# A change to a kernel

A Trainium2 kernel in raw Bass. Each change is traced through the code before it is run; then its result is given, and at the end why.

## The inputs

The reference program's inputs, by name, type and shape:

~~~text
L0_attn_a_h: float32 [8, 512, 128]
L0_attn_a_Wqvk: float32 [128, 384]
L0_attn_a_Wo: float32 [128, 128]
L0_attn_b_Wq: float32 [128, 128]
L0_attn_b_bq: float32 [128]
L0_attn_b_Wdown: float32 [128, 32]
L0_attn_b_bdown: float32 [32]
L0_attn_b_Wup: float32 [32, 256]
L0_attn_b_bup: float32 [256]
L0_attn_b_Wout: float32 [128, 128]
L0_attn_b_bout: float32 [128]
L0_ffn_gate_w: float32 [128, 24]
L0_ffn_gate_b: float32 [24]
L0_ffn_w1: float32 [24, 128, 512]
L0_ffn_b1: float32 [24, 512]
L0_ffn_w2: float32 [24, 512, 128]
L0_ffn_b2: float32 [24, 128]
~~~

## The kernel

This version passes the check below. Parts that the changes do not touch are left out, as marked.

~~~python
import math
from contextlib import ExitStack
import concourse.bass as bass
from concourse import mybir
F32 = mybir.dt.float32
BF16 = mybir.dt.bfloat16
I32 = mybir.dt.int32
ALU = mybir.AluOpType
ACT = mybir.ActivationFunctionType
AX = mybir.AxisListType
P = 128
D = 128
BATCH, SEQ = 8, 512
TILES = BATCH * SEQ // P
TPB = SEQ // P
H, HD = 16, 8
QUADS = H // 4
UNITS = BATCH * QUADS
STEPS = 10
LAG = 15
AHEAD = 6
SPLIT_AHEAD = 2
PT_SLOTS = 2 * STEPS
QS_RING, KT_RING, V_RING = 4, 4, 12
RING = 2 * TPB
EPS = 1e-5
NEG = -1e30
SLOTS = 6
HEADW = 64
HALF = 64
K48 = SLOTS * HD
LATENT = 32
NE, FF = 24, 512
FC = FF // P
GT = 4
TOKENS = TILES * P
REGION = TOKENS + P
DUMMY = NE * REGION
ROW_W = D + 2
STEP = 8
READ_AT = 4
WEIGHTS_AHEAD = 3
SPIN_TURNED, SPIN_QUERIES, SPIN_EXPS = 2, 2, 18
ROW_TILES = STEP * -(-((2 * TOKENS - NE) // P + NE) // STEP)
GROUPS = TILES // GT
CELLS = GROUPS * NE
HEAD = CELLS - NE - 1
def last_tile_of(g):
    return (2 * (g + 1) * GT * P + NE * (P - 1)) // P - 1
def fetch_at(g):
    return last_tile_of(g) + STEP
def combine_at(g):
    return last_tile_of(g) + 6
def send_at(g):
    return fetch_at(g) + 9
W2_EXPERTS = 6
NOWHERE = 2 * 2 * TOKENS
def hybrid_layer(nc, h, Wqvk, Wo, gate_w, gate_b, w1, w2pack, b1, b2, Wq, bq, Wdown, bdown, Wup, bup, Wout, bout, out):
    ctx = ExitStack()
    with ctx:
        def sb(name, shape, dt=F32):
            return ctx.enter_context(nc.sbuf_tensor(name, shape, dt))
        def ps(name, shape, dt=F32):
            return ctx.enter_context(nc.psum_tensor(name, shape, dt))
        def sem(name):
            return ctx.enter_context(nc.semaphore(name))
        X = sb("X", [P, TILES, D])
        NHALF = sb("NHALF", [P, GT])
        ONE = sb("ONE", [P, 1])
        IDF = sb("IDF", [P, P])
        IDB = sb("IDB", [P, P], BF16)
        LA = sb("LA", [P, 2, P], BF16)
        RA = sb("RA", [P, HALF], BF16)
        LB = sb("LB", [P, 2, P], BF16)
        RB = sb("RB", [P, HALF], BF16)
        WQ = sb("WQ", [D, 3 * D])
        WO = sb("WO", [D, D])
        XN = sb("XN", [P, D])
        ZB = sb("ZB", [P, SEQ], BF16)
        XT = sb("XT", [D, P])
        QK = sb("QK", [P, 2, 2, QUADS, TPB, 4 * HD])
        R1 = sb("R1", [P, 2, D])
        QS = sb("QS", [P, QS_RING, 4 * TPB, HEADW], BF16)
        KS = sb("KS", [P, 2, 4 * TPB, HEADW], BF16)
        QT = sb("QT", [P, 2, 2, TPB, P], BF16)
        QT2 = sb("QT2", [P, 2, 2, TPB, P], BF16)
        KT = sb("KT", [P, KT_RING, 2, TPB, P], BF16)
        V = sb("V", [P, V_RING, H, HD + 1])
        PX = sb("PX", [P, 2, 4, 4])
        NMP = sb("NMP", [P, 2, 2, TPB, 4])
        NM, NMH = NMP[:, :, 0], NMP[:, :, 1]
        PT = sb("PT", [P, PT_SLOTS, SEQ])
        OS = sb("OS", [P, 2, SEQ])
        RS = sb("RS", [P, 4 * TPB])
        WV = sb("WV", [P, TPB, D])
        WVT = sb("WVT", [D, TPB, P])
        XG = sb("XG", [P, 2, GT, 2, ROW_W])
        XGT = sb("XGT", [D, GT, P])
        spent_qk = QK[:, :, :, :, :, :].rearrange("p b i q t c -> p (b i q t c)")
        spent_o = OS[:, :, :].rearrange("p a t -> p (a t)")
        spent_wv = WV[:, :, :].rearrange("p t c -> p (t c)")
        XS = spent_wv[:, 0:2 * D].rearrange("p (a d) -> p a d", a=2)
        XST = spent_wv[:, 2 * D:4 * D].rearrange("p (a t) -> p a t", a=2)
        GW = sb("GW", [D, NE])
        GB = sb("GB", [P, NE])
        ONER = sb("ONER", [1, P])
        UT = sb("UT", [P, P], BF16)
        ONESB = sb("ONESB", [P, P], BF16)
        STAT = sb("STAT", [P, GT, 6])
        MEAN = sb("MEAN", [P, RING, 2])
        RSD = sb("RSD", [P, RING])
        SHIFT = sb("SHIFT", [P, RING])
        STG = sb("STG", [P, GT, 6])
        MEG = sb("MEG", [P, GT, 2])
        RSG = sb("RSG", [P, GT])
        SHG = sb("SHG", [P, GT])
        RSG1 = sb("RSG1", [P, GT])
        IOTA_E = sb("IOTA_E", [P, NE])
        IOTA_J = sb("IOTA_J", [ROW_TILES, 1])
        DEST = sb("DEST", [P, TILES, 2], I32)
        FIRST = sb("FIRST", [P, GT, NE])
        RANKS = sb("RANKS", [P, GT, NE])
        MSK = sb("MSK", [P, GT, NE], BF16)
        TOP = sb("TOP", [P, 2, GT])
        TDIF = sb("TDIF", [P, GT])
        EXPD = sb("EXPD", [P, GT])
        EXP1 = sb("EXP1", [P, GT])
        RUNS = sb("RUNS", [P, GROUPS + 1, NE])
        POS = sb("POS", [P, 2, GT, 2], I32)
        spent_kt = KT[0:ROW_TILES, :, :, :, :].rearrange("p r g t c -> p (r g t c)").bitcast(F32)
        def scratch(at, n):
            return spent_kt[:, at:at + n]
        TK = scratch(0, CELLS + NE)
        TI = spent_kt.bitcast(I32)[:, CELLS + NE:2 * (CELLS + NE)]
        TN, TEND = scratch(2 * (CELLS + NE), CELLS), scratch(3 * CELLS + 2 * NE, CELLS)
        TV, TDV = scratch(4 * CELLS + 2 * NE, CELLS + 1), scratch(5 * CELLS + 3 * NE, CELLS)
        TSUM = scratch(6 * CELLS + 3 * NE, 2 * CELLS)
        DE = sb("DE", [P, CELLS])
        ERB = sb("ERB", [ROW_TILES, 2])
        ERF = sb("ERF", [ROW_TILES, 2])
        EJ = sb("EJ", [1, ROW_TILES], I32)
        RJ = sb("RJ", [1, ROW_TILES], I32)
        B1 = sb("B1", [P, NE * FC])
        W2 = sb("W2", [P, NE, FC * D])
        B2R = sb("B2R", [P, NE * D])
        YB = sb("YB", [P, 2, D])
        XI = sb("XI", [P, STEP, ROW_W])
        XI_I, XG_I = (x.bitcast(I32) for x in (XI[:, :, :], XG[:, :, :, :, :]))
        XIT = sb("XIT", [D, 2, P])
        weights = PT[:, :, :].rearrange("p s t -> p (s t)")
        in_keys = weights[:, 0:STEP * FF]
        W1 = in_keys.rearrange("p (a n) -> p a n", a=STEP)
        HT = QT[:, :, :, :, :].rearrange("p a g s t -> p (a g s t)").bitcast(F32).rearrange("p (a c t) -> p a c t", a=2, c=FC)
        WARM = sb("WARM", [P, 1])
        SETTLE = sb("SETTLE", [P, 1])
        Y = sb("Y", [P, 4, D])
        ahead_of_last = weights[:, 8 * FF:16 * FF].rearrange("p (a k t d) -> p a k t d", a=4, k=2, t=GT)
        of_last = weights[:, 4 * FF:6 * FF].rearrange("p (k t d) -> p k t d", k=2, t=GT)
        def arrived(g):
            return of_last if g == GROUPS - 1 else ahead_of_last[:, g % 4]
        f_w_in = sem("f_w_in")
        f_const = sem("f_const")
        f_empty = [sem(f"f_empty{i}") for i in range(GROUPS // 2)]
        f_refill = sem("f_refill")
        f_stat = sem("f_stat")
        f_var = sem("f_var")
        f_pow = sem("f_pow")
        f_rstd = sem("f_rstd")
        r_stat = sem("r_stat")
        r_var = sem("r_var")
        r_g1 = sem("r_g1")
        r_g2 = sem("r_g2")
        r_pow = sem("r_pow")
        r_rstd = sem("r_rstd")
        r_more = sem("r_more")
        f_eps = sem("f_eps")
        r_eps = sem("r_eps")
        bf_pow = sem("bf_pow")
        br_pow = sem("br_pow")
        r_xg = sem("r_xg")
        r_xg2 = sem("r_xg2")
        r_xadd = sem("r_xadd")
        r_xT = sem("r_xT")
        r_xTc = sem("r_xTc")
        r_lg = sem("r_lg")
        r_link = sem("r_link")
        r_mask = sem("r_mask")
        r_top = sem("r_top")
        r_exp = sem("r_exp")
        r_number = sem("r_number")
        r_rank = sem("r_rank")
        r_pos = sem("r_pos")
        r_gate = sem("r_gate")
        r_scat = [sem(f"r_scat{i}") for i in range(2)]
        e_link = sem("e_link")
        e_flat = sem("e_flat")
        e_turned = sem("e_turned")
        w2_in = sem("w2_in")
        b2_in = sem("b2_in")
        f_biased = sem("f_biased")
        e_settled = sem("e_settled")
        e_tables = sem("e_tables")
        f_load = [sem(f"f_load{i}") for i in range(STEP)]
        f_xiT = sem("f_xiT")
        f_xit = sem("f_xit")
        f_up = sem("f_up")
        f_gelu = sem("f_gelu")
        f_down = sem("f_down")
        f_y = sem("f_y")
        f_ys = [sem(f"f_ys{i}") for i in range(STEP)]
        f_yc = [sem(f"f_yc{g}") for g in range(GROUPS)]
        f_ysum = sem("f_ysum")
        f_done = sem("f_done")
        rows_in = nc.dram_tensor("rows_in", [(NE + 1) * REGION, ROW_W], F32, kind="Internal").ap()
        rows_out = nc.dram_tensor("rows_out", [2 * TOKENS, D], F32, kind="Internal").ap()
        rows_out_v = rows_out.rearrange("(k t p) d -> p k t d", p=P, k=2)
        R_LINKS = 15
        E_HEAD, E_LINKS = 15, 26
        BQ_W = sb("BQ_W", [D, D])
        BQ_B = sb("BQ_B", [1, D])
        BD_W = sb("BD_W", [D, LATENT])
        BD_B = sb("BD_B", [LATENT, 1])
        BU_W = sb("BU_W", [LATENT + 1, 2 * D])
        BO_W = sb("BO_W", [D, D])
        BO_B = sb("BO_B", [1, D])
        LT = sb("LT", [LATENT + 1, 2, P])
        QKR = in_keys[:, 0:16 * D].rearrange("p (a b h d) -> p a b h d", a=RING, b=2, h=H)
        VB = spent_qk[:, 0:8 * D].rearrange("p (a h d) -> p a h d", a=RING, h=H)
        PROD = weights[:, 8 * FF:16 * FF].rearrange("p (a h g d) -> p a h g d", a=2, h=H, g=H)
        ATT = spent_qk[:, 12 * D:16 * D].rearrange("p (a h g) -> p a h g", a=2, h=H)
        AMX = sb("AMX", [P, 2, H])
        spent_qs = QS[:, :, :, :].rearrange("p r t c -> p (r t c)").bitcast(F32)
        PROD2 = [x.rearrange("p (g h d) -> p g h d", g=H, h=H) for x in (weights[:, 16 * FF:20 * FF], spent_qs)]
        ASUM = sb("ASUM", [P, H])
        ARS = sb("ARS", [P, 2, H])
        BWV = spent_o[:, 4 * D:6 * D].rearrange("p (a d) -> p a d", a=2)
        BWVT = spent_o[:, 6 * D:8 * D].rearrange("p (a t) -> p a t", a=2)
        b_w_in = sem("b_w_in")
        b_const = sem("b_const")
        b_xs = sem("b_xs")
        b_xsT = sem("b_xsT")
        b_xst = sem("b_xst")
        b_ql = sem("b_ql")
        b_lat = sem("b_lat")
        b_kv = sem("b_kv")
        b_qk = sem("b_qk")
        b_v = sem("b_v")
        b_prod = sem("b_prod")
        b_att = sem("b_att")
        b_max = sem("b_max")
        b_ex = sem("b_ex")
        b_p2 = sem("b_p2")
        b_red2 = sem("b_red2")
        b_sum = sem("b_sum")
        b_rs = sem("b_rs")
        b_wv = sem("b_wv")
        b_wvT = sem("b_wvT")
        b_wvt = sem("b_wvt")
        b_o = sem("b_o")
        b_x = sem("b_x")
        banks = [ps(f"bank{i}", [P, SEQ]) for i in range(8)]
        psA, psB = banks[0:2], banks[2:4]
        psO, psM = banks[4], banks[5]
        psT = banks[6][:, :].bitcast(BF16).rearrange("p (g s t) -> p g s t", g=2, s=TPB)
        psG = banks[7]
        def choice(at, *shape):
            n = math.prod(shape)
            x = psG[:, at:at + n]
            return x if len(shape) == 1 else x.rearrange("p (a b) -> p a b", a=shape[0])
        LG, CAND = choice(0, GT, NE), choice(9 * NE, GT, NE)
        O1H = [FIRST, choice(13 * NE, GT, NE)]
        TOP2, IDX, POSF = choice(17 * NE, GT), choice(GT * NE, GT), choice(GT * NE, GT, 2)
        psXI, psH, psY = banks[0:2], banks[2:4], banks[4:6]
        psP, psF, psS = banks[0:2], banks[2], banks[4:6]
        EX = [banks[i][:, 0:H * H].rearrange("p (h g) -> p h g", h=H) for i in (3, 6)]
        x_in = [sem(f"x_in{b}") for b in range(BATCH)]
        w_in = sem("w_in")
        const_a = sem("const_a")
        const_ready = sem("const_ready")
        xn_done = sem("xn_done")
        xT_done = sem("xT_done")
        xT_copied = sem("xT_copied")
        qkv_done = sem("qkv_done")
        qk_copied = sem("qk_copied")
        v_copied = sem("v_copied")
        hi_done = sem("hi_done")
        mid_done = sem("mid_done")
        r1_done = sem("r1_done")
        parts_done = sem("parts_done")
        qT_done = sem("qT_done")
        kT_done = sem("kT_done")
        q2T_done = sem("q2T_done")
        qT_copied = sem("qT_copied")
        kT_copied = sem("kT_copied")
        q2T_copied = sem("q2T_copied")
        scoresA_done = sem("scoresA_done")
        max_done = sem("max_done")
        m_hi_done = sem("m_hi_done")
        nm_done = sem("nm_done")
        m_done = sem("m_done")
        scoresB_done = sem("scoresB_done")
        exp_done = sem("exp_done")
        pv_done = sem("pv_done")
        o_copied = sem("o_copied")
        oT_done = sem("oT_done")
        rs_done = sem("rs_done")
        wv_done = sem("wv_done")
        wvT_done = sem("wvT_done")
        wvT_copied = sem("wvT_copied")
        wo_done = sem("wo_done")
        x1_done = sem("x1_done")
        out_sent = sem("out_sent")
        const_v = sem("const_v")
        zeros_in = sem("zeros_in")
        h_v = h.rearrange("b (t p) d -> p (b t) d", p=P)
        out_v = out.rearrange("b (t p) d -> p (b t) d", p=P)
        block = ctx.enter_context(nc.Block())
        def wait(eng, semaphore, n):
            if not isinstance(n, int) or n > 0:
                eng.wait_ge(semaphore, n)
        def exists(T):
            return not isinstance(T, int) or 0 <= T < TILES
        def routed(n):
            return not isinstance(n, int) or 0 <= n < TILES // GT
        STATS_J = {5: 0, 6: 1, 7: 2, 8: 3, 10: 4, 11: 5}
        NORM_J = {13: 0, 14: 1, 17: 2, 18: 3}
        TURN_J, COPY_J, SECOND_J, LOGITS_J, EXP_J, RANKS_J = 20, 21, 22, 23, 35, 36
        TOP_J = {24: 0, 25: 1, 26: 2, 27: 3, 28: 4, 29: 5, 30: 6, 31: 7, 32: 8, 33: 9, 34: 10, 35: 11}
        ROWS_J = {37: 0, 38: 1, 40: 2, 41: 3}
        SENDS = {11: ((0, 0), (0, 1), (1, 0)), 12: ((1, 1), (2, 0)), 13: ((2, 1), (3, 0), (3, 1))}
        LN_J = {2: 0, 4: 1, 5: 2, 6: 3, 8: 4, 10: 5}
        def over_steps(slot):
            for n in range((TPB - AHEAD) * STEPS, (UNITS + 9) * STEPS):
                slot(n, n // STEPS, n % STEPS)
        def unit(u):
            return 0 <= u < UNITS
        def ready(u):
            return min(max(u, 0), UNITS)
        def batches_added(u):
            return min(max((u - 2) // 4, 0), BATCH)
        def routes(n):
            return [(g, n - 40 * g - 60) for g in range(GROUPS) if 0 <= n - 40 * g - 60 < 80]
        def ffn_consts_pool(pool):
# ... lines 344 to 346 left out
            pool.memset(ONER[:, :], 1.0).then_inc(f_const, 1)
            pool.memset(XI[:, :, :], 0.0).then_inc(f_const, 1)
            pool.iota(IOTA_E[:, :], pattern=[[1, NE]], base=0, channel_multiplier=0,
                      allow_small_or_imprecise_dtypes=True).then_inc(f_const, 1)
            pool.iota(IOTA_J[:, :], pattern=[[0, 1]], base=0, channel_multiplier=1,
                      allow_small_or_imprecise_dtypes=True).then_inc(f_const, 1)
            pool.iota(RUNS[:, 0, :], pattern=[[REGION, NE]], base=0, channel_multiplier=0,
                      allow_small_or_imprecise_dtypes=True).then_inc(f_const, 1)
            pool.iota(DEST[:, :, :], pattern=[[P, TILES], [TOKENS, 2]], base=0, channel_multiplier=1).then_inc(f_const, 1)
            pool.wait_ge(f_const, 9)
            pool.affine_select(out=UT[:, :], in_=UT[:, :], compare_op=ALU.is_gt, fill=0.0, base=0,
                               pattern=[[1, P]], channel_multiplier=-1).then_inc(f_const, 1)
            pool.iota(XI_I[:, :, D + 1], pattern=[[0, STEP]], base=NOWHERE, channel_multiplier=0).then_inc(f_const, 1)
            pool.memset(DE[:, NE - 1:CELLS - 1:NE], float(1 - NE)).then_inc(f_const, 1)
            pool.memset(DE[:, CELLS - 1:CELLS], 0.0).then_inc(f_const, 1)
        def empty_rows(sp, ph, c):
            places = rows_in.rearrange("(e r) w -> e r w", r=REGION)
            chunk = P * STEP
            for e in range(0, NE, 6):
                sp.dma_start(places[e:e + 6, c * chunk:(c + 1) * chunk, :].rearrange("e (p a) w -> p e (a w)", p=P),
                             XI[:, :, :].rearrange("p a w -> p (a w)").unsqueeze(1).broadcast_to([P, 6, STEP * ROW_W])
                             ).then_inc(f_empty[c], 16)
            if c == GROUPS // 2 - 1:
                sp.dma_start(places[:, TOKENS:REGION, :].rearrange("e p w -> p e w")[:, 0:NE],
                             XI[:, 0:1, :].broadcast_to([P, NE, ROW_W])).then_inc(f_empty[c], 16)
                if ph == 0:
                    sp.dma_start(rows_in[DUMMY:DUMMY + P, :], XI[:, 0, :]).then_inc(f_empty[c], 16)
        def emptied(eng, ph, c):
            last = c == GROUPS // 2 - 1
            eng.wait_ge(f_empty[c], 16 * ((4 + last) * (ph + 1) + last))
        def ffn_consts_sp(sp):
            sp.dma_start(GW[:, :], gate_w).then_inc(f_w_in, 16)
            sp.dma_start(GB[:, :], gate_b.broadcast_to([P, NE])).then_inc(f_w_in, 16)
            sp.wait_ge(f_const, 13)
            for c in range(GROUPS // 2):
                empty_rows(sp, 0, c)
        def spin(pe, bank, times):
            for i in range(times):
                pe.matmul(bank[:, :], ZB[:, 0:P], ZB[:, :], start=True, stop=True)
        def tiles_at(x, T, count=1):
            return x[:, bass.ds(T, count), :]
        def row_at(x, T):
            return x[:, bass.ds(T, 1), :].rearrange("p a d -> p (a d)")
# ... lines 390 to 411 left out
        def group_deviation(pool, n, par):
            group = slice(par * GT, (par + 1) * GT)
            deviation(pool, n, MEAN[:, group, :], RSD[:, group], SHIFT[:, group], f_var, f_pow, f_rstd)
        def add_eps(dve, n, stats, var_done, done):
            dve.wait_ge(var_done, n + 1)
            dve.tensor_scalar(stats[:, :, 0], stats[:, :, 0], -1.0, None, ALU.mult)
            dve.tensor_scalar(stats[:, :, 1], stats[:, :, 1], EPS, None, ALU.add).then_inc(done, 1)
        def power(pool, n, stats, rsd, shift, eps_done, power_done, done):
            pool.wait_ge(eps_done, n - GROUPS + 1)
            pool.tensor_tensor(rsd, stats[:, :, 1], NHALF[:, :], ALU.pow).then_inc(power_done, 1)
            pool.wait_ge(power_done, n - GROUPS + 1)
            pool.tensor_tensor(shift, stats[:, :, 0], rsd, ALU.mult).then_inc(done, 1)
        def group_power(pool, n, par):
            group = slice(par * GT, (par + 1) * GT)
            power(pool, n, MEAN[:, group, :], RSD[:, group], SHIFT[:, group], f_eps, bf_pow, f_rstd)
        def route_power(pool, n):
            wait(pool, r_xg, n)
            wait(pool, r_xadd, n)
            power(pool, n, MEG, RSG[:, :], SHG[:, :], r_eps, br_pow, r_rstd)
# ... lines 431 to 445 left out
        def route_deviation(pool, n):
            wait(pool, r_xg, n)
            deviation(pool, n, MEG, RSG[:, :], SHG[:, :], r_var, r_pow, r_rstd)
# ... lines 449 to 456 left out
        def route_numbers(pool, n, par, T0):
            wait(pool, r_scat[par], 16 * GT * (n - par))
            pool.tensor_copy(XG_I[:, par, :, :, D + 1], tiles_at(DEST, T0, GT)).then_inc(r_number, 1)
        def route_transpose(pe, n, par):
            pe.wait_ge(r_xg, n + 1)
            wait(pe, r_pos, n)
            for t in range(GT):
                mm = pe.transpose(psG[:, t * P:(t + 1) * P], XG[:, par, t, 0, 0:D], IDF[:, :])
            mm.then_inc(r_xT, 1)
        def route_copy(act, n):
            act.wait_ge(r_xT, n + 1)
            act.activation(XGT[:, :, :], psG[:, :].rearrange("p (t c) -> p t c", t=GT), ACT.Copy).then_inc(r_xTc, 1)
        def route_second(act, n, par):
            act.wait_ge(r_xg, n + 1)
            act.activation(XG[:, par, :, 1, 0:D], XG[:, par, :, 0, 0:D], ACT.Copy).then_inc(r_xg2, 1)
        def route_logits(pe, n):
            pe.wait_ge(r_xTc, n + 1)
            for t in range(GT):
                mm = pe.matmul(psG[:, t * NE:(t + 1) * NE], XGT[:, t, :], GW[:, :], start=True, stop=True)
            mm.then_inc(r_lg, 1)
        def linker(dve, done, base):
            count = [0]
            def link(ins):
                count[0] += 1
                ins.then_inc(done, 1)
                dve.wait_ge(done, base + count[0])
            return link
        def over_e(x):
            return x.unsqueeze(2).broadcast_to([P, GT, NE])
        def over_t(x):
            return x.unsqueeze(1).broadcast_to([P, GT, NE])
# ... lines 488 to 513 left out
        def route_exp(act, n):
            act.wait_ge(r_top, n + 1)
            act.activation(EXPD[:, :], TDIF[:, :], ACT.Exp).then_inc(r_exp, 1)
        def route_ranks(pe, n):
# ... lines 518 to 520 left out
            for b in range(GT):
                mm = pe.matmul(ranks[:, b + 1:GT + 1], ONESB[:, :], MSK[:, b:b + 1, :].broadcast_to([P, GT - b, NE]),
                               start=False, stop=(b == GT - 1), skip_group_check=True)
            mm.then_inc(r_rank, 1)
        def route_rows(dve, n, par, i):
            wait(dve, r_link, R_LINKS * n + 12 + min(i, 3))
# ... lines 527 to 549 left out
        def keep_more(dve, n):
            wait(dve, r_xadd, n)
            dve.wait_ge(r_rstd, n + 1)
            dve.tensor_scalar(RSG1[:, :], RSG[:, :], 1.0, None, ALU.add).then_inc(r_more, 1)
        def keep_scaled(act, n, T0):
            act.wait_ge(r_more, n - GROUPS + 1)
            for t in range(GT):
                a = act.activation(row_at(X, T0 + t), row_at(X, T0 + t), ACT.Identity, scale=RSG1[:, t:t + 1], bias=SHG[:, t:t + 1])
            a.then_inc(r_xadd, 1)
        def route_keep(eng, n, par, T0):
            eng.tensor_tensor(tiles_at(X, T0, GT), tiles_at(X, T0, GT), XG[:, par, :, 0, 0:D], ALU.add).then_inc(r_xadd, 1)
        def route_settle(pool, n):
            pool.wait_ge(r_xg2, n + 1)
            pool.wait_ge(r_pos, n + 1)
            pool.wait_ge(r_gate, n + 1)
            pool.wait_ge(r_number, n + 1)
        def route_send(pool, n, par, rows):
            if rows[0] == (0, 0):
                emptied(pool, n // GROUPS, n % GROUPS // 2)
            for t, k in rows:
                pool.indirect_dma_start(out=rows_in, in_=XG[:, par, t, k, :], in_offset=None,
                                        out_offset=bass.IndirectOffsetOnAxis(ap=POS[:, par, t, k:k + 1], axis=0),
                                        ).then_inc(r_scat[par], 16)
# ... lines 573 to 581 left out
        def cell_places(dve, link, c0, c1):
            n = (c1 - c0) // NE
            link(dve.tensor_tensor(TV[:, c0:c1], TK[:, c0 + NE:c1 + NE], TEND[:, c0:c1], ALU.subtract))
            link(dve.scalar_tensor_tensor(TV[:, c0:c1].rearrange("p (q e) -> p q e", e=NE),
                                          TV[:, c0:c1].rearrange("p (q e) -> p q e", e=NE), float(P),
                                          RUNS[0:ROW_TILES, 0:1, :].broadcast_to([ROW_TILES, n, NE]), ALU.mult, ALU.add))
        def passed_cells(dve, link, c0, c1, total):
            steps = TSUM[:, 0:2 * (c1 - c0)].rearrange("p (a c) -> p a c", a=2)
            link(dve.tensor_tensor(TDV[:, c0:c1], TV[:, c0 + 1:c1 + 1], TV[:, c0:c1], ALU.subtract))
            dve.scalar_tensor_tensor(steps[:, 0], TEND[:, c0:c1], IOTA_J[:, :], DE[0:ROW_TILES, c0:c1], ALU.is_le, ALU.mult)
            link(dve.scalar_tensor_tensor(steps[:, 1], TEND[:, c0:c1], IOTA_J[:, :], TDV[:, c0:c1], ALU.is_le, ALU.mult))
            link(dve.tensor_reduce(total, steps, AX.X, ALU.add))
        def ones_over(n):
            return ONE[0:ROW_TILES, :].broadcast_to([ROW_TILES, n])
# ... lines 596 to 624 left out
        def numbers(eng, name, table, most, count=STEP):
            regs = [eng.alloc_register(f"{name}{u}") for u in range(count)]
            def read(j0):
                eng.load(regs, table[0:1, j0:j0 + count])
                return [eng.snap(r, min_val=0, max_val=most) for r in regs]
            return read
        def read_ahead(eng, name, *tables):
            readers = [[numbers(eng, f"{name}{h}_{i}_", table, most) for i, (table, most) in enumerate(tables)]
                       for h in range(2)]
            def read(c):
                if c < ROW_TILES // STEP:
                    now[c % 2] = [r(STEP * c) for r in readers[c % 2]]
            return read
        def tile_number(j, i=0):
            return now[j // STEP % 2][i][j % STEP]
        def over_rows(body, read=None, back=READ_AT):
            if read:
                read(0)
            for j in range(ROW_TILES):
                if read and j % STEP == back:
                    read(j // STEP + 1)
                body(j, j % STEP)
        def per_buffer(ph, j, dmas):
            return 16 * dmas * (ph * (ROW_TILES // STEP) + j // STEP + 1)
        def sent_before(eng, ph, j, back):
            if j >= back or ph == 1:
                eng.wait_ge(f_ys[(j - back) % STEP], per_buffer(ph, j - back, 1))
        def fetch(eng, ph, g, k):
            if 4 <= g < GROUPS - 1:
                eng.wait_ge(f_done, 2 * (ph * GROUPS + g - 3))
            eng.dma_start(arrived(g)[:, k, :, :],
                          rows_out_v[:, k, g * GT:(g + 1) * GT, :]).then_inc(f_yc[g], 16)
        def experts_sp(sp, ph):
            base = ph * ROW_TILES
            sp.wait_ge(e_tables, ph + 1)
            def load_weights(j, u):
                e = tile_number(j, 0)
                sp.dma_start(W1[:, u, :], w1[bass.ds(e, 1), :, :].rearrange("a p n -> (a p) n")).then_inc(f_load[u], 16)
            def load_rows(j, u):
                r = tile_number(j, 1)
                sp.dma_start(XI[:, u, :], rows_in[bass.ds(r, P), :]).then_inc(f_load[u], 16)
            def load(j, u):
                if j == 0:
                    for i in range(WEIGHTS_AHEAD):
                        load_weights(i, i)
                if WEIGHTS_AHEAD <= j + WEIGHTS_AHEAD < ROW_TILES:
                    if j + WEIGHTS_AHEAD >= STEP:
                        sp.wait_ge(f_up, base + j + WEIGHTS_AHEAD - STEP + 1)
                    load_weights(j + WEIGHTS_AHEAD, (u + WEIGHTS_AHEAD) % STEP)
                sent_before(sp, ph, j, STEP)
# ... lines 675 to 677 left out
                        sp.wait_ge(r_scat[par], 16 * GT * GROUPS * (ph + 1))
                load_rows(j, u)
            def send_tiles(T0, T1):
                sp.wait_ge(f_done, 2 * GROUPS + T1 // 2)
                sp.dma_start(out_v[:, T0:T1, :], X[:, T0:T1, :]).then_inc(out_sent, 16)
            def body(j, u):
                load(j, u)
                for g in range(GROUPS - 1):
                    if j == fetch_at(g):
                        fetch(sp, ph, g, 0)
                        fetch(sp, ph, g, 1)
                    if ph == 1 and j == send_at(g):
                        send_tiles(g * GT, (g + 1) * GT)
            over_rows(body, read_ahead(sp, f"sp_number{ph}", (EJ, NE - 1), (RJ, DUMMY)))
            for i in range(STEP):
                sp.wait_ge(f_ys[i], 16 * (ROW_TILES // STEP) * (ph + 1))
            fetch(sp, ph, GROUPS - 1, 0)
            if ph == 0:
                fetch(sp, ph, GROUPS - 1, 1)
                sp.wait_ge(f_refill, 2)
                for c in range(GROUPS // 2):
                    empty_rows(sp, 1, c)
            if ph == 1:
                for g in range(GROUPS - 1):
                    if send_at(g) >= ROW_TILES:
                        send_tiles(g * GT, (g + 1) * GT)
                send_tiles(TILES - GT, TILES - 2)
                send_tiles(TILES - 2, TILES)
        def experts_pool(pool, ph):
            base = ph * ROW_TILES
            def body(j, u):
                pool.wait_ge(f_y, base + j + 1)
                wait(pool, e_settled, base + j)
                pool.tensor_tensor(SETTLE[:, 0:1], ONE[:, :], ONE[:, :], ALU.mult).then_inc(e_settled, 1)
                pool.indirect_dma_start(out=rows_out, out_offset=bass.IndirectOffsetOnAxis(ap=XI_I[:, u, D + 1:D + 2], axis=0),
                                        in_=Y[:, u % 4, :], in_offset=None, bounds_check=2 * TOKENS - 1,
                                        oob_is_err=False).then_inc(f_ys[u], 16)
                for g in range(2):
                    if ph == 0 and j == combine_at(g) + 10:
                        group_power(pool, GROUPS + g, g)
            over_rows(body)
            if ph == 0:
                for i in range(STEP):
                    pool.wait_ge(f_ys[i], 16 * (ROW_TILES // STEP))
                pool.memset(XI[:, :, :], 0.0).then_inc(f_refill, 1)
                pool.wait_ge(f_refill, 1)
                pool.iota(XI_I[:, :, D + 1], pattern=[[0, STEP]], base=NOWHERE, channel_multiplier=0).then_inc(f_refill, 1)
        def experts_act(act, ph):
            base = ph * ROW_TILES
            act.activation(WARM[:, :], ONE[:, :], ACT.Gelu)
            act.wait_ge(e_tables, ph + 1)
            act.wait_ge(w2_in, 16 * (NE // W2_EXPERTS + 1))
            def gelu(j, u):
                e = tile_number(j)
                act.wait_ge(f_up, base + j + 1)
                for c in range(FC):
                    a = act.activation(HT[:, u % 2, c, :], psH[u % 2][:, c * P:(c + 1) * P], ACT.Gelu,
                                       bias=B1[:, bass.ds(e * FC + c, 1)])
                a.then_inc(f_gelu, 1)
            over_rows(gelu, read_ahead(act, f"act_expert{ph}", (EJ, NE - 1)))
            if ph == 1:
                for i in range(STEP):
                    act.wait_ge(f_ys[i], 16 * (ROW_TILES // STEP) * (ph + 1))
                fetch(act, ph, GROUPS - 1, 1)
        def experts_pe(pe, ph):
            base = ph * ROW_TILES
            def turn(j, u):
                pe.wait_ge(f_load[u], per_buffer(ph, j, 2))
                pe.transpose(psXI[u % 2][:, 0:P], XI[:, u, 0:D], IDF[:, :]).then_inc(f_xiT, 1)
            def up(j, u):
                pe.wait_ge(f_xit, base + j + 1)
                for c in range(FC):
                    mm = pe.matmul(psH[u % 2][:, c * P:(c + 1) * P], W1[:, u, c * P:(c + 1) * P], XIT[:, u % 2, :],
                                   start=True, stop=True)
                mm.then_inc(f_up, 1)
            def down(j, u):
                e = tile_number(j)
                if j + 1 >= ROW_TILES:
                    pe.wait_ge(f_y, base + j - 1)
                pe.wait_ge(f_gelu, base + j + 1)
                for c in range(FC):
                    mm = pe.matmul(psY[u % 2][:, 0:D], HT[:, u % 2, c, :],
                                   W2[:, bass.ds(e, 1), c * D:(c + 1) * D].rearrange("p a d -> p (a d)"),
                                   start=(c == 0), stop=(c == FC - 1))
                mm.then_inc(f_down, 1)
            def body(j, u):
                if j + 1 < ROW_TILES:
                    up(j + 1, (u + 1) % STEP)
                if j + 2 < ROW_TILES:
                    turn(j + 2, (u + 2) % STEP)
                down(j, u)
            pe.wait_ge(e_flat, ph + 1)
            for i in range(2):
                mm = pe.matmul(psG[0:1, i * P:i * P + ROW_TILES], ERF[:, i:i + 1], IDF[0:ROW_TILES, 0:ROW_TILES],
                               start=True, stop=True)
            mm.then_inc(e_turned, 1)
            pe.wait_ge(e_tables, ph + 1)
            pe.wait_ge(w2_in, 16 * (NE // W2_EXPERTS + 1))
            turn(0, 0)
            turn(1, 1)
            up(0, 0)
            over_rows(body, read_ahead(pe, f"pe_expert{ph}", (EJ, NE - 1)))
        def add_fetched(dve, ph, g, half):
            y = arrived(g)[:, :, 2 * half:2 * half + 2]
            if half == 0:
                dve.wait_ge(f_yc[g], 32 * (ph + 1))
            dve.tensor_tensor(y[:, 0], y[:, 0], y[:, 1], ALU.add).then_inc(f_ysum, 1)
        def add_to_tokens(dve, ph, g, half):
            dve.wait_ge(f_ysum, 2 * (ph * GROUPS + g) + half + 1)
            x = tiles_at(X, GT * g + 2 * half, 2)
            dve.tensor_tensor(x, x, arrived(g)[:, 0, 2 * half:2 * half + 2], ALU.add).then_inc(f_done, 1)
        def combine(dve, ph, g, step):
            (add_fetched, add_to_tokens)[step % 2](dve, ph, g, step // 2)
        def experts_dve(dve, ph):
            base = ph * ROW_TILES
            def xi_copy(j, u):
                dve.wait_ge(f_xiT, base + j + 1)
                dve.tensor_copy(XIT[:, u % 2, :], psXI[u % 2][:, 0:P]).then_inc(f_xit, 1)
            def gated(j, u):
                e = tile_number(j)
                dve.wait_ge(f_down, base + j + 1)
                dve.tensor_tensor(YB[:, u % 2, :], psY[u % 2][:, 0:D], B2R[:, bass.ds(e * D, D)], ALU.add).then_inc(f_biased, 1)
                sent_before(dve, ph, j, 4)
                dve.wait_ge(f_biased, base + j + 1)
                dve.tensor_scalar(Y[:, u % 4, :], YB[:, u % 2, :], XI[:, u, D:D + 1], None, ALU.mult).then_inc(f_y, 1)
            def body(j, u):
                if j + 2 < ROW_TILES:
                    xi_copy(j + 2, (u + 2) % STEP)
                gated(j, u)
                for g in range(GROUPS - 1):
                    step = j - combine_at(g)
                    if g == 0 and step == 0:
                        dve.wait_ge(r_xadd, GROUPS * (ph + 1))
                    if 0 <= step < 4:
                        combine(dve, ph, g, step)
                    if ph == 0 and g < 2:
                        if step == 4:
                            dve.wait_ge(f_done, 2 * (g + 1))
                        for i in ((0,), (1,), (2, 3, 4, 5))[step - 4] if 4 <= step < 7 else ():
                            group_stats(dve, GROUPS + g, GT * g, g, i)
                        if step == 7:
                            add_eps(dve, GROUPS + g, MEAN[:, g * GT:(g + 1) * GT, :], f_var, f_eps)
            dve.wait_ge(b2_in, 16)
            dve.wait_ge(e_tables, ph + 1)
            xi_copy(0, 0)
            xi_copy(1, 1)
            over_rows(body, read_ahead(dve, f"dve_expert{ph}", (EJ, NE - 1)))
            for step in range(4):
                combine(dve, ph, GROUPS - 1, step)
        def over_eights(slot):
            for T in range(-3, TILES + 3 * GT):
                slot(T, T % RING, T // GT)
        def attb_load(sp):
            for dst, src in ((BQ_W[:, :], Wq), (BQ_B[:, :], bq), (BD_W[:, :], Wdown), (BD_B[:, :], bdown),
                             (BU_W[0:LATENT, :], Wup), (BU_W[LATENT:LATENT + 1, :], bup), (BO_W[:, :], Wout),
                             (BO_B[:, :], bout)):
                sp.dma_start(dst, src).then_inc(b_w_in, 16)
        def attb_pool(pool):
            def products(T, s):
                par, heads = s % 2, H // 4
                q, k = (QKR[:, s, i] for i in range(2))
                pool.wait_ge(b_qk, 2 * (T + 1))
                wait(pool, b_att, T - 1)
                for a in range(0, H, heads):
                    pool.tensor_tensor(PROD[:, par, a:a + heads], q[:, a:a + heads].unsqueeze(2).broadcast_to([P, heads, H, HD]),
                                       k.unsqueeze(1).broadcast_to([P, heads, H, HD]), ALU.mult).then_inc(b_prod, 1)
            def slot(T, s, g):
                if exists(T + 1):
                    products(T + 1, (s + 1) % RING)
                if s % GT == 0 and 2 <= g + 1 < GROUPS:
                    group_power(pool, GROUPS + g + 1, (g + 1) % 2)
                if s % GT == 3 and routed(g - 1):
                    route_power(pool, GROUPS + g - 1)
                if s % GT == 0 and routed(g - 2):
                    route_numbers(pool, GROUPS + g - 2, g % 2, GT * (g - 2))
                if s % GT == 1 and routed(g - 3):
                    route_settle(pool, GROUPS + g - 3)
                if s % GT == 1 and routed(g - 3) and g >= GROUPS:
                    rows = [(t, k) for t in range(GT) for k in range(2)]
                    route_send(pool, GROUPS + g - 3, (g - 3) % 2, rows)
                if s % GT > 0 and routed(g - 3) and g < GROUPS:
                    rows = (((0, 0), (0, 1), (1, 0)), ((1, 1), (2, 0), (2, 1)), ((3, 0), (3, 1)))[s % GT - 1]
                    route_send(pool, GROUPS + g - 3, (g - 3) % 2, rows)
            pool.wait_ge(f_done, 2 * (GROUPS - 1))
            over_eights(slot)
        def attb_pe(pe):
            def turn_in(T, s):
                pe.wait_ge(b_xs, T + 1)
                wait(pe, b_v, T - 1)
                pe.transpose(psP[s % 2][:, 0:P], XS[:, s % 2, :], IDF[:, :]).then_inc(b_xsT, 1)
                if T < 4:
                    spin(pe, psF, SPIN_EXPS if T == 3 else SPIN_TURNED)
            def queries(T, s):
                ps_ = psP[s % 2]
                pe.wait_ge(b_xst, T + 1)
                pe.matmul(ps_[:, 0:D], XST[:, s % 2, :], BQ_W[:, :], start=True, stop=False)
                pe.matmul(ps_[:, 0:D], ONER[:, :], BQ_B[:, :], start=False, stop=True)
                pe.matmul(ps_[0:LATENT, D:D + P], BD_W[:, :], XST[:, s % 2, :], start=True, stop=True).then_inc(b_ql, 1)
                if T < 3:
                    spin(pe, psF, SPIN_QUERIES)
            def keys(T, s):
                pe.wait_ge(b_lat, T + 1)
                pe.matmul(psP[s % 2][:, 2 * D:4 * D], LT[:, s % 2, :], BU_W[:, :], start=True, stop=True).then_inc(b_kv, 1)
            def turn_out(T, s):
                pe.wait_ge(b_wv, T + 1)
                wait(pe, b_x, T)
                pe.transpose(psF[:, 0:P], BWV[:, s % 2, :], IDF[:, :]).then_inc(b_wvT, 1)
            def project_out(T, s):
                pe.wait_ge(b_wvt, T + 1)
                pe.matmul(psF[:, 0:D], BWVT[:, s % 2, :], BO_W[:, :], start=True, stop=False)
                pe.matmul(psF[:, 0:D], ONER[:, :], BO_B[:, :], start=False, stop=True).then_inc(b_o, 1)
            def total(T, s, half):
                if half == 0:
                    pe.wait_ge(b_p2, T + 1)
                    if T == 0:
                        pe.wait_ge(f_y, ROW_TILES)
                    wait(pe, b_wv, T - 1)
                for v in range(half * H // 2, (half + 1) * H // 2):
                    mm = pe.matmul(psS[s % 2][:, 0:D], IDF[:, :], PROD2[s % 2][:, v, :, :], start=(v == 0), stop=(v == H - 1))
                if half == 1:
                    mm.then_inc(b_sum, 1)
            def slot(T, s, g):
                if s % GT == 0 and routed(g - 3):
# ... lines 901 to 921 left out
            def turned_in(T, s):
                act.wait_ge(b_xsT, T + 1)
                act.activation(XST[:, s % 2, :], psP[s % 2][:, 0:P], ACT.Copy).then_inc(b_xst, 1)
            def latents(T, s):
                act.wait_ge(b_ql, T + 1)
                act.activation(LT[0:LATENT, s % 2, :], psP[s % 2][0:LATENT, D:D + P], ACT.Identity, bias=BD_B[:, :]).then_inc(b_lat, 1)
# ... lines 928 to 936 left out
            def normalize(T, s, g):
                if s % GT == 0:
                    act.wait_ge(f_rstd, GROUPS + g + 1)
                act.activation(XS[:, s % 2, :], row_at(X, T), ACT.Identity, scale=RSD[:, s:s + 1],
                               bias=SHIFT[:, s:s + 1]).then_inc(b_xs, 1)
            def exps(T, s):
                act.wait_ge(b_max, T + 1)
                wait(act, b_red2, T - 1)
                wait(act, b_p2, T - 1)
                for h in range(H):
                    a = act.activation(EX[s % 2][:, h, :], ATT[:, s % 2, h, :], ACT.Exp, bias=AMX[:, s % 2, h:h + 1])
                a.then_inc(b_ex, 1)
# ... lines 949 to 976 left out
        def attb_dve(dve):
            def tile_at(x, T):
                return x[:, bass.ds(T, 1), :].rearrange("p a d -> p (a d)")
            def slot(T, s, g):
                V = (s - 1) % RING
# ... lines 982 to 1039 left out
            def load_batch(b):
                sp.dma_start(X[:, b * TPB:(b + 1) * TPB, :], h_v[:, b * TPB:(b + 1) * TPB, :]).then_inc(x_in[b], 16)
# ... lines 1042 to 1060 left out
            def spread(x, n):
                return x.unsqueeze(2).broadcast_to([P, H, n, HD])
            def ones(n):
                return ONE[:, :].unsqueeze(2).unsqueeze(3).broadcast_to([P, H, n, HD])
# ... lines 1065 to 1078 left out
        def normalize(pool, T):
            r = T % RING
            if T % GT == 0:
                pool.wait_ge(f_rstd, T // GT + 1)
            wait(pool, xT_done, T)
            pool.tensor_scalar(XN[:, :], row_at(X, T), MEAN[:, r, 0:1], RSD[:, r:r + 1], ALU.subtract,
                               ALU.mult).then_inc(xn_done, 1)
        @block.gpsimd
        def _(pool):
            pool.memset(NHALF[:, :], -0.5).then_inc(const_a, 1)
            pool.memset(ONE[:, :], 1.0).then_inc(const_a, 1)
            pool.memset(IDF[:, :], 0.0).then_inc(const_a, 1)
            pool.memset(IDB[:, :], 0.0).then_inc(const_a, 1)
            pool.memset(LA[:, :, :], 0.0).then_inc(const_a, 1)
# ... lines 1093 to 1095 left out
            pool.wait_ge(const_a, 8)
            for m in (IDF, IDB):
                pool.affine_select(out=m[:, :], in_=m[:, :], compare_op=ALU.not_equal, fill=1.0, base=0,
                                   pattern=[[-1, P]], channel_multiplier=1).then_inc(const_ready, 1)
            ffn_consts_pool(pool)
            group_deviation(pool, 0, 0)
            pool.wait_ge(f_rstd, 1)
            count = [2]
            def mark(x, width, op, fill, base, step, by_row):
                pool.affine_select(out=x, in_=x, compare_op=op, fill=fill, base=base, pattern=[[step, width]],
                                   channel_multiplier=by_row).then_inc(const_ready, 1)
                count[0] += 1
# ... lines 1108 to 1152 left out
        def _(pe):
            def rows_of(j):
                return slice(HEADW * (j % 2), HEADW * (j % 2) + HEADW)
            def x_transpose(T):
                u = T - AHEAD
                pe.wait_ge(xn_done, T + 1)
                wait(pe, wv_done, ready(u - 2))
                wait(pe, x1_done, batches_added(u))
                wait(pe, v_copied, T)
                pe.transpose(psM[:, 0:P], XN[:, :], IDF[:, :]).then_inc(xT_done, 1)
            def project(T):
                pe.wait_ge(xT_copied, T + 1)
                pe.matmul(psM[:, 0:3 * D], XT[:, :], WQ[:, :], start=True, stop=True).then_inc(qkv_done, 1)
            def transposes(src, done):
                for g in range(2):
                    for t in range(TPB):
                        mm = pe.transpose(psT[:, g, t, :], src[:, 4 * t + 2 * g:4 * t + 2 * g + 2, :], IDB[:, :])
                mm.then_inc(done, 1)
            def q_transposes(u):
                pe.wait_ge(parts_done, 2 * u + 2)
                wait(pe, q2T_copied, u - 1)
                wait(pe, kT_copied, u)
                transposes(QS[:, u % QS_RING], qT_done)
            def k_transposes(u):
                pe.wait_ge(qT_copied, u + 1)
                transposes(KS[:, u % 2], kT_done)
            def q2_transposes(u):
                pe.wait_ge(m_done, u + 1)
                pe.wait_ge(kT_copied, ready(u + 2))
                transposes(QS[:, u % QS_RING], q2T_done)
            def mask(diagonals, rows, left, right, m, done):
                for half in range(2):
                    mm = pe.matmul(diagonals[:, :, HALF * half:HALF * half + HALF], left[rows, half, :],
                                   right[rows, :].unsqueeze(1).broadcast_to([HALF, m, HALF]), start=False,
                                   stop=(half == 1), skip_group_check=True)
                mm.then_inc(done, 1)
            def scoresA(n, u, k):
                bank = psA[n % 2]
# ... lines 1191 to 1220 left out
            def pv(u, piece):
# ... lines 1222 to 1226 left out
                for t, q0, q1 in (((0, 0, 256),), ((0, 256, 512),), ((1, 128, 512),), ((3, 384, 512), (2, 256, 512)))[piece]:
                    for j in range(4):
# ... lines 1229 to 1234 left out
                        if t == 3:
                            p_ = PT[:, slot0 + 4 + j, 384:512]
                        mm = pe.matmul(psO[32 * j:32 * j + HD + 1, q0:q1], V[:, (T0 + t) % V_RING, 4 * (u % QUADS) + j, :], p_,
                                       start=(piece == 0), stop=(t == 2), skip_group_check=True)
                if piece == 3:
                    mm.then_inc(pv_done, 1)
            def o_transposes(u):
                pe.wait_ge(o_copied, u + 1)
                pe.wait_ge(v_copied, ready(u + 2 + AHEAD + 1))
                wait(pe, x1_done, batches_added(u + 2))
                wait(pe, wv_done, u)
                for t in range(TPB):
                    mm = pe.transpose(psM[:, t * P:(t + 1) * P], OS[:, u % 2, t * P:(t + 1) * P], IDF[:, :])
                mm.then_inc(oT_done, 1)
            def wv_transposes(b):
                pe.wait_ge(wv_done, QUADS * (b + 1))
                for t in range(TPB):
                    mm = pe.transpose(psM[:, t * P:(t + 1) * P], WV[:, t, :], IDF[:, :])
                mm.then_inc(wvT_done, 1)
            def out_project(b):
                pe.wait_ge(wvT_copied, b + 1)
                for t in range(TPB):
                    mm = pe.matmul(psM[:, t * P:(t + 1) * P], WVT[:, t, :], WO[:, :], start=True, stop=True)
                mm.then_inc(wo_done, 1)
            def slot(n, u, k):
                if unit(u):
# ... lines 1261 to 1288 left out
            def first_batch():
                pe.wait_ge(const_ready, 2)
                for T in range(TPB):
                    pe.wait_ge(xn_done, T + 1)
                    pe.transpose(psM[:, T * P:(T + 1) * P], WV[:, T, :], IDF[:, :]).then_inc(xT_done, 1)
                pe.wait_ge(w_in, 32)
                for T in range(TPB):
                    pe.wait_ge(xT_copied, T + 1)
                    pe.matmul(banks[T][:, 0:3 * D], WVT[:, T, :], WQ[:, :], start=True, stop=True).then_inc(qkv_done, 1)
            first_batch()
            pe.wait_ge(f_const, 13)
# ... lines 1300 to 1311 left out
        def _(act):
            def xT_copy(T):
                act.wait_ge(xT_done, T + 1)
                act.activation(XT[:, :], psM[:, 0:P], ACT.Copy).then_inc(xT_copied, 1)
# ... lines 1316 to 1323 left out
            def first_batch():
# ... lines 1325 to 1333 left out
                for T in range(TPB):
                    qkv_copy(T, banks[T])
            def qT_copy(u):
                act.wait_ge(qT_done, u + 1)
                act.activation(QT[:, u % 2], psT, ACT.Copy).then_inc(qT_copied, 1)
            def kT_copy(u):
                act.wait_ge(kT_done, u + 1)
                act.activation(KT[:, u % KT_RING], psT, ACT.Copy).then_inc(kT_copied, 1)
            def exps(m, u, k):
                if k == 0:
                    wait(act, pv_done, u - 1)
                act.wait_ge(scoresB_done, m + 1)
                act.activation(PT[:, m % PT_SLOTS, :], psB[m % 2][:, :], ACT.Exp, scale=float(D) ** -0.5).then_inc(exp_done, 1)
            def o_copy(u):
                act.wait_ge(pv_done, u + 1)
                wait(act, oT_done, u - 1)
                act.activation(OS[:, u % 2, :], psO[:, :], ACT.Copy).then_inc(o_copied, 1)
            def wvT_copy(b):
                act.wait_ge(wvT_done, b + 1)
                act.activation(WVT[:, :, :], psM[:, :].rearrange("p (t c) -> p t c", t=TPB), ACT.Copy).then_inc(wvT_copied, 1)
# ... lines 1354 to 1385 left out
            def q2T_copy(u):
                dve.wait_ge(q2T_done, u + 1)
                dve.tensor_copy(QT2[:, u % 2], psT).then_inc(q2T_copied, 1)
# ... lines 1389 to 1426 left out
            def add_attention(b):
                dve.wait_ge(wo_done, b + 1)
                dve.tensor_tensor(tiles_at(X, TPB * b, TPB), tiles_at(X, TPB * b, TPB),
                                  psM[:, :].rearrange("p (t c) -> p t c", t=TPB), ALU.add).then_inc(x1_done, 1)
# ... lines 1431 to 1484 left out
_OUTS = [((BATCH, SEQ, D), 'float32')]
def kernel(**inputs):
# ... lines 1487 to 1512 left out
    for name, x in given.items():
        a = _np.ascontiguousarray(x)
        arrays[f"in_{name}_dram"] = a
        args.append(nc.dram_tensor(f"in_{name}_dram", a.shape, _mybir.dt.from_np(a.dtype), kind="ExternalInput").ap())
    for i, (shape, dtype) in enumerate(_OUTS):
        dt = _mybir.dt.from_np(_np.dtype(dtype))
        args.append(nc.dram_tensor(f"out_{i}_dram", shape, dt, kind="ExternalOutput").ap())
# ... lines 1520 to 1523 left out
~~~

## The check

Each version is built for the chip and then run in the instruction-level simulator with its race detector on. The run must end, and the outputs must be finite and agree with the reference within bounds. A version can fail by a data race, a semaphore race, a deadlock, NaN or inf, wrong values, a read of memory that it has not written, or a refusal by the build. The simulator fills memory that was never written with NaN and refuses most reads of bytes that still belong to an earlier tile.

## Change 1, to the kernel above

~~~diff
--- before.py
+++ after.py
@@ -40,6 +40,7 @@
 STEP = 8
 READ_AT = 4
 WEIGHTS_AHEAD = 3
+TURN_AHEAD = 3
 SPIN_TURNED, SPIN_QUERIES, SPIN_EXPS = 2, 2, 18
 ROW_TILES = STEP * -(-((2 * TOKENS - NE) // P + NE) // STEP)
 GROUPS = TILES // GT
@@ -146,7 +147,7 @@
         YB = sb("YB", [P, 2, D])
         XI = sb("XI", [P, STEP, ROW_W])
         XI_I, XG_I = (x.bitcast(I32) for x in (XI[:, :, :], XG[:, :, :, :, :]))
-        XIT = sb("XIT", [D, 2, P])
+        XIT = sb("XIT", [D, 3, P])
         weights = PT[:, :, :].rearrange("p s t -> p (s t)")
         in_keys = weights[:, 0:STEP * FF]
         W1 = in_keys.rearrange("p (a n) -> p a n", a=STEP)
@@ -270,7 +271,8 @@
         LG, CAND = choice(0, GT, NE), choice(9 * NE, GT, NE)
         O1H = [FIRST, choice(13 * NE, GT, NE)]
         TOP2, IDX, POSF = choice(17 * NE, GT), choice(GT * NE, GT), choice(GT * NE, GT, 2)
-        psXI, psH, psY = banks[0:2], banks[2:4], banks[4:6]
+        psXI = [banks[i][:, 0:P] for i in (0, 1, 6)]
+        psH, psY = banks[2:4], banks[4:6]
         psP, psF, psS = banks[0:2], banks[2], banks[4:6]
         EX = [banks[i][:, 0:H * H].rearrange("p (h g) -> p h g", h=H) for i in (3, 6)]
         x_in = [sem(f"x_in{b}") for b in range(BATCH)]
@@ -743,11 +745,11 @@
             base = ph * ROW_TILES
             def turn(j, u):
                 pe.wait_ge(f_load[u], per_buffer(ph, j, 2))
-                pe.transpose(psXI[u % 2][:, 0:P], XI[:, u, 0:D], IDF[:, :]).then_inc(f_xiT, 1)
+                pe.transpose(psXI[j % 3], XI[:, u, 0:D], IDF[:, :]).then_inc(f_xiT, 1)
             def up(j, u):
                 pe.wait_ge(f_xit, base + j + 1)
                 for c in range(FC):
-                    mm = pe.matmul(psH[u % 2][:, c * P:(c + 1) * P], W1[:, u, c * P:(c + 1) * P], XIT[:, u % 2, :],
+                    mm = pe.matmul(psH[u % 2][:, c * P:(c + 1) * P], W1[:, u, c * P:(c + 1) * P], XIT[:, j % 3, :],
                                    start=True, stop=True)
                 mm.then_inc(f_up, 1)
             def down(j, u):
@@ -763,8 +765,8 @@
             def body(j, u):
                 if j + 1 < ROW_TILES:
                     up(j + 1, (u + 1) % STEP)
-                if j + 2 < ROW_TILES:
-                    turn(j + 2, (u + 2) % STEP)
+                if j + TURN_AHEAD < ROW_TILES:
+                    turn(j + TURN_AHEAD, (u + TURN_AHEAD) % STEP)
                 down(j, u)
             pe.wait_ge(e_flat, ph + 1)
             for i in range(2):
@@ -773,8 +775,8 @@
             mm.then_inc(e_turned, 1)
             pe.wait_ge(e_tables, ph + 1)
             pe.wait_ge(w2_in, 16 * (NE // W2_EXPERTS + 1))
-            turn(0, 0)
-            turn(1, 1)
+            for i in range(TURN_AHEAD):
+                turn(i, i)
             up(0, 0)
             over_rows(body, read_ahead(pe, f"pe_expert{ph}", (EJ, NE - 1)))
         def add_fetched(dve, ph, g, half):
@@ -792,7 +794,7 @@
             base = ph * ROW_TILES
             def xi_copy(j, u):
                 dve.wait_ge(f_xiT, base + j + 1)
-                dve.tensor_copy(XIT[:, u % 2, :], psXI[u % 2][:, 0:P]).then_inc(f_xit, 1)
+                dve.tensor_copy(XIT[:, j % 3, :], psXI[j % 3]).then_inc(f_xit, 1)
             def gated(j, u):
                 e = tile_number(j)
                 dve.wait_ge(f_down, base + j + 1)
@@ -801,8 +803,8 @@
                 dve.wait_ge(f_biased, base + j + 1)
                 dve.tensor_scalar(Y[:, u % 4, :], YB[:, u % 2, :], XI[:, u, D:D + 1], None, ALU.mult).then_inc(f_y, 1)
             def body(j, u):
-                if j + 2 < ROW_TILES:
-                    xi_copy(j + 2, (u + 2) % STEP)
+                if j + TURN_AHEAD < ROW_TILES:
+                    xi_copy(j + TURN_AHEAD, (u + TURN_AHEAD) % STEP)
                 gated(j, u)
                 for g in range(GROUPS - 1):
                     step = j - combine_at(g)
@@ -819,8 +821,8 @@
                             add_eps(dve, GROUPS + g, MEAN[:, g * GT:(g + 1) * GT, :], f_var, f_eps)
             dve.wait_ge(b2_in, 16)
             dve.wait_ge(e_tables, ph + 1)
-            xi_copy(0, 0)
-            xi_copy(1, 1)
+            for i in range(TURN_AHEAD):
+                xi_copy(i, i)
             over_rows(body, read_ahead(dve, f"dve_expert{ph}", (EJ, NE - 1)))
             for step in range(4):
                 combine(dve, ph, GROUPS - 1, step)
~~~

### Trace

**Step 1. The hunks in order.**
- `TURN_AHEAD = 3` is a new constant beside `STEP = 8`.
- `XIT` grows from two to three slots of P fp32, so from 1024 to 1536 bytes per partition.
- `psXI` becomes the first P columns of banks 0, 1 and 6. `psH` stays on banks 2 and 3, `psY` on banks 4 and 5.
- `turn` writes `psXI[j % 3]` and increments `f_xiT`. `up` reads `XIT[:, j % 3, :]` and increments `f_up`.
- PE `body` turns tile j+3 instead of j+2, between `up(j + 1)` and `down(j)`.
- The PE prologue turns tiles 0, 1 and 2.
- `xi_copy` uses `j % 3` on both sides and increments `f_xit`.
- DVE `body` copies tile j+3 before `gated(j, u)`.
- The DVE prologue copies tiles 0, 1 and 2.

**Step 2. Loop sizes.** TOKENS is 32 * 128 = 4096. (8192 - 24) // 128 = 63, plus 24 is 87, rounded up to 88 by STEP. So ROW_TILES is 88 and base is 0 or 88. Slot `u` is j % 8, whose parity equals that of j. The index j % 3 uses j itself, and every caller passes the matching j, so the ring does not break at u's wrap from 7 to 0.

**Step 3. Can `turn(j+3)` overwrite a psXI slot that is still being copied?** It writes slot j % 3, last read by `xi_copy(j)`. Just before it, `up(j + 1)` executes `pe.wait_ge(f_xit, base + j + 1)` with its own j being j+1, so f_xit is at least base + j + 2. At j = 0, f_xit >= 2 covers copies 0 and 1, and `turn(3)` writes slot 0. At j = 40, f_xit >= 42 covers copy 40. At j = 84, the last turn is tile 87 and f_xit >= 86 covers copy 84. That wait closes it.

**Step 4. Can `xi_copy(j+3)` overwrite an XIT slot that `up(j)` still reads?** The copy waits for f_xiT >= base + j + 4, met when `turn(j+3)` completes. PE issues that transpose after `up(j+1)`, hence after `up(j)`. The Trainium skill's page on TensorE states that matmuls start and complete in program order, and a transpose is a matmul. At j = 0, `turn(3)` follows `up(0)` and `up(1)`. Slot reuse in XIT is ordered.

**Step 5. Prologue and supply: is there a deadlock?** PE issues turns 0 to 2 once `f_load[0..2]` reach 32. DVE copies 0 to 2, then waits in body(0) for f_xiT >= 4. PE reaches `turn(3)` after `up(1)`, which needs only f_xit >= 2. For a middle trip, `turn(j+3)` needs rows j+3; their load waits for the scatter of tile j-5, and the weights issued in the same SP trip (tile j+6) wait for f_up >= base + j - 1, which is `up(j-2)`. At j = 40 these are scatter 35 and `up(38)`, both reachable without `down(40)`. No cycle appears on the printed lines.

**Step 6. What else did the old position of `xi_copy` order?** The buffer to test is `psY`. `down(j)` writes `psY[u % 2][:, 0:D]` with `start=(c == 0)`. The last reader of that bank is `gated(j-2)`, through `dve.tensor_tensor(YB[:, u % 2, :], psY[u % 2][:, 0:D], ...)`. The only explicit PE guard is:

`if j + 1 >= ROW_TILES:` / `pe.wait_ge(f_y, base + j - 1)`

This runs only at j = 87. All other trips depend on an indirect order.

Before the change, `up(j+1)` waited for `xi_copy(j+1)`. DVE issued that copy in body(j-1), after `gated(j-2)` from body(j-2). Passing `up(j+1)` therefore placed PE behind the psY read of tile j-2. At the last j there is no `up`, which explains the explicit wait.

**Step 7. The same chain after the change, with numbers.** DVE now issues copies 0, 1, 2, then body(0) = copy 3, gated 0; body(1) = copy 4, gated 1.
- PE body(0): `up(1)` waits for f_xit >= 2, then `turn(3)`, then `down(0)` writes bank 4.
- PE body(1): `up(2)` waits for f_xit >= 3, then `turn(4)`, then `down(1)` writes bank 5.
- PE body(2): `up(3)` waits for f_xit >= 4, then `turn(5)`, then `down(2)` writes bank 4.

f_xit = 4 comes from copy 3, which DVE issues before `gated(0)`. So `down(2)` has no order after the read of bank 4 by `gated(0)`. For j = 40, f_xit >= 42 is copy 41, issued in DVE body(38) before `gated(38)`, the reader of bank 4. For j = 86, f_xit >= 88 is copy 87, in body(84) before `gated(84)`. Only j = 87 is guarded, by f_y >= 86.

**Step 8. Does another wait restore that order?** `down(2)` also waits for f_gelu >= 3. `gelu` waits only for `f_up` once started, and writes HT; nothing there follows DVE's psY read. `turn(5)` waits for `f_load[5]`: in phase 0 `sent_before` does not wait for j < 8, and its weight load needs no slot reuse. In mid-loop, `turn(43)` reaches back through `f_ys` to tile 35 only, and so to f_y of tile 35, not tile 38. The fetches' waits on `f_done` concern groups already combined, in DVE order before the tile in question. The left-out lines of `load` test `r_scat`, as their last printed line shows, and `load(5)` in phase 0 comes before any expert result is needed. No printed path supplies f_y of j-2.

**Step 9. What the overlap means.** A DVE read and a PE write touch the same bank, all four quadrants and the same 128 columns. The Trainium skill's PSUM page says that two engines on one bank × quadrant must be guarded by a semaphore and that the chip does not arbitrate. `gated(0)` may also wait for `f_down >= 1` and be late, which does not bind PE.

**Step 10. Remaining places.** HT: `gelu(j)` waits for `up(j)`, issued after `down(j-2)`, unchanged. psH: `up(j+1)` follows `down(j-1)`, which waited for gelu j-1. Y and YB keep their waits. Bank 6 was used by `psT` and by `EX`; the PE turns follow `e_tables`, whose producers are partly left out, so the handover is not fully decidable here. After phase 0, `exps` waits for `b_max`, produced by DVE; those lines are left out. The operands of `turn` and `xi_copy` are fp32, 512 bytes in one bank, legal for PE output and a DVE read. SBUF growth is 512 bytes.

**Step 11. Weighing.** The three-slot rings themselves are ordered. The moved copy removes the only order between `gated(j-2)` reading psY and `down(j)` writing it, from j = 2 to j = 86 in both phases. It is missing on every schedule, so a race detector should report it first, on bank 4. Wrong values would need the write to overtake the read and are less likely to be seen first. The forecast is a data race.

Verdict before the run: it fails with a data race (chance of passing: 5 in 100).

### Result

The version failed with a data race.

~~~text
PsumBankConflict: PSUM bank conflict (core 0): PE WRITE(bank4) and the earlier DVE READ(bank4) both use PSUM bank 4, partitions 0-31, and nothing orders them: the earlier instruction is DVE instruction #963 and engine PE is only synchronized with DVE instructions through #962.
Prior Instruction I-28698 : DVE TensorTensor out=[dt.float32@YB_set:[[256, 128], [1, 128]]] in=[dt.float32@bank4_set:[[512, 128], [1, 128]], dt.float32@B2R_set:R[DVE_tmp_28703][[3072, 128], [1, 128]]] op=AluOpType.add  update:S[f_biased]++1
Current Instruction I-11186 :  PE Matmult out=[dt.float32@bank4_set:[[512, 128], [1, 128]]] in=[dt.float32@W2_set:R[PE_tmp_11184][[12288, 128], [1, 128]], dt.float32@QT_set:[[1024, 128], [1, 128]]] start_tensor_calc=True stop_tensor_calc=False tile_size=(128, 128) tile_position=(0, 0) 
~~~

## Trying a fix

Step 7 found it: PE's Matmult is `down(2)` writing bank 4, DVE #963 is the `TensorTensor` of `gated(0)` updating `f_biased`, and PE's knowledge ends at #962, before that read. The repair must order every `down(j)` after `gated(j-2)`, as the `f_y` guard does only at j = 87.

~~~diff
--- before.py
+++ after.py
@@ -755,6 +755,5 @@
             def down(j, u):
                 e = tile_number(j)
-                if j + 1 >= ROW_TILES:
-                    pe.wait_ge(f_y, base + j - 1)
+                wait(pe, f_y, base + j - 1)
                 pe.wait_ge(f_gelu, base + j + 1)
                 for c in range(FC):
~~~

`f_y` at base + j - 1 covers `gated(j-2)` and its psY read; for j = 2 the count is 1, and `wait` skips counts of 0 or less. No cycle follows: `gated(j-2)` needs `down(j-2)` and at most copy j+1, whose turn PE issues before `down(j-2)`. No space is added. The remaining risk is the bank 6 handover, which rests partly on left-out lines but likely passes through DVE before `e_tables`. Chance of passing: 88 in 100.

The patched version passed the check.

The pass shows, in the simulator, that the order holds and that the added wait causes no deadlock; the patched version was not run on a chip. It cures the fault with more order than psY needs: `f_y` follows the multiply and, through `sent_before`, the scatter of tile j-6, while a wait on `f_biased` for the same count would cover the psY read. The kernel before the change had this wider order too, because DVE issued copy j+1 after all of `gated(j-2)`. "needs `down(j-2)` and at most copy j+1" omits that scatter and DVE's other waits in earlier trips, such as those on `f_yc` and `r_xadd`. That the trip is `down(2)` is only likely.

## Why change 1 failed

The deciding rule is the detector's, and the PSUM page states it too: two engines on one bank × quadrant need an order. Before the change, `up(j+1)` waited for a copy that DVE issued after `gated(j-2)`, which protected `down(j)`.

A chip is exposed too: by the PSUM page an overlap raises `PSUM_COLLISION` and the reader mostly gets wrong data. Whether the timing on a chip brings the two together was not tested.

The trace in hindsight. The trace's forecast was right. Steps 6 and 7 decided it; their numbers recount correctly (`f_xit` 4 at j = 2, 42 at j = 40, 88 at j = 86).

Step 8 is false in one clause: "`load(5)` in phase 0 comes before any expert result is needed". `load(5)` first issues the weights of tile 8 and waits for `f_up` >= 8 - 8 + 1 = 1, that is `up(0)`. That wait adds no order after `gated(0)`, so the finding stands.

The same step's remark on `r_scat`, and step 10's on bank 6 and `b_max`, rested on left-out lines. The patched version keeps bank 6 and the three-slot rings, so those doubts are settled for the simulator only.

To carry over. When a producer's copy is moved one tile further ahead of other work on its engine, list every buffer whose reuse was ordered only because the copy's semaphore came after that work, and recount which instruction the same wait value now reaches.
